# A change to a kernel

A Trainium2 kernel in raw Bass. Each change is traced through the code before it is run; then its result is given, and at the end why.

## The kernel

This version passes the check below.

~~~python
from contextlib import ExitStack
import concourse.bass as bass
from concourse import mybir
F32 = mybir.dt.float32
F32R = mybir.dt.float32r
I32 = mybir.dt.int32
ALU = mybir.AluOpType
ACT = mybir.ActivationFunctionType
AX = mybir.AxisListType.X
D = 128
S = 128
HD = 8
HEADS = 16
GRP = 4
UNIT = 8
SEQ = 2
T = SEQ * S
HID_T = 3
VW = HD + 1
PW = 2 * VW
NQK = 3
EPS = 1e-5
W_SCALE = 1.0 / 127.0
SCORE_SCALE = float(HD) ** -0.5
DMA = 16
K, Q = 0, 1
SLOTS = {K: ((0, 2), (1,)), Q: ((0, 1), (2,))}
MAX_ROWS = slice(3, 128, 16)
def build(nc, x, ctx_T, w_qk, w_vo, columns, bo, w_gu, w_dn, out):
    NB = x.shape[0]
    BT = NB * SEQ
    NU = BT * 2
    with ExitStack() as stack:
        def sb(name, shape, dt=F32):
            return stack.enter_context(nc.sbuf_tensor(name, shape, dt))
        totals = {}
        def sem(name, total):
            s = stack.enter_context(nc.semaphore(name))
            totals[s] = total
            return s
        def wait(eng, s, count):
            count = min(count, totals[s])
            if count > 0:
                eng.wait_ge(s, count)
        def has(m):
            return 0 <= m < NB
        gu_int = sb("gu_int", [D, 2, HID_T, D], I32)
        dn_int = sb("dn_int", [D, HID_T, D], I32)
        wqkT = sb("wqkT", [D, 2, D])
        wvoT = sb("wvoT", [D, 2, D])
        guT = sb("guT", [D, 2, HID_T, D])
        dnT = sb("dnT", [D, HID_T, D])
        ident = sb("ident", [D, D])
        cols = sb("cols", [D, 5])
        bv_wide = sb("bv_wide", [D, D])
        bo_all = sb("bo_all", [D, D])
        tanh_g = sb("tanh_g", [D, 2])
        out_bias = sb("out_bias", [D, D])
        ones_rows = sb("ones_rows", [32, GRP * T], F32R)
        zero_rows = sb("zero_rows", [32, GRP * T], F32R)
        x_all = sb("x_all", [S, NB, SEQ, D])
        c_all = sb("c_all", [D, NB, T])
        stats = sb("stats", [S, 2, 2, 6])
        var_eps = sb("var_eps", [S, 2, SEQ])
        neg_half = sb("neg_half", [S, SEQ])
        rstd = sb("rstd", [S, 2, SEQ])
        xn = sb("xn", [S, SEQ, D])
        xnT = sb("xnT", [D, 2, T])
        qk_hi = sb("qk_hi", [D, 2, 2, T], F32R)
        qk_lo = sb("qk_lo", [D, 2, 2, T], F32R)
        rows = {K: sb("k_rows", [D, NQK, GRP, T], F32R), Q: sb("q_rows", [D, NQK, GRP, T], F32R)}
        v_ones = sb("v_ones", [S, 2, SEQ, HEADS, PW])
        neg_max = sb("neg_max", [S, SEQ, D])
        neg_max_T = sb("neg_max_T", [HEADS, SEQ, 2, S], F32R)
        probs = sb("probs", [S, 2, UNIT, S])
        o_raw = sb("o_raw", [D, T])
        o_inv = sb("o_inv", [S, HEADS])
        o_tok = sb("o_tok", [S, D])
        oT = sb("oT", [D, S])
        xn2 = sb("xn2", [S, SEQ, D])
        xn2T = sb("xn2T", [D, T])
        th = sb("th", [D, HID_T, T])
        up = sb("up", [D, HID_T, T])
        gated = sb("gated", [D, HID_T, T])
        hT = sb("hT", [D, HID_T, T])
        def banks(name, n=1):
            return stack.enter_context(nc.psum_tensor(name, [128, n * 512], F32))
        ps_m = banks("ps_m", 2)
        ps_s = banks("ps_s", 2)
        ps_o = banks("ps_o")
        ps_t = banks("ps_t")
        ps_a = banks("ps_a")
        ps_b = banks("ps_b")
        ffn_bank = [ps_b, ps_a, ps_a]
        x_loaded = [sem(f"x_loaded{m}", DMA) for m in range(NB)]
        c_loaded = [sem(f"c_loaded{m}", DMA) for m in range(NB)]
        w_qk_in = sem("w_qk_in", DMA)
        cols_in = sem("cols_in", DMA)
        w_vo_in = sem("w_vo_in", DMA)
        bo_in = sem("bo_in", DMA)
        w_ffn_in = sem("w_ffn_in", 2 * DMA)
        ones_landed = sem("ones_landed", NQK * DMA)
        zero_landed = sem("zero_landed", NB * DMA)
        spread = {K: sem("k_spread", 3 * NB * DMA), Q: sem("q_spread", 3 * NB * DMA)}
        max_landed = [sem(f"max_landed{b}", NB * 2 * DMA) for b in range(SEQ)]
        stored = sem("stored", NB * DMA)
        ident_set = sem("ident_set", 3)
        rows_set = sem("rows_set", 2)
        neg_max_set = sem("neg_max_set", 1)
        v_cleared = sem("v_cleared", 1)
        v_ones_set = sem("v_ones_set", 2)
        o_cleared = sem("o_cleared", 1)
        tanh_ready = sem("tanh_ready", 1)
        wo_ready = sem("wo_ready", 1)
        bv_set = sem("bv_set", 1)
        bias_summed = sem("bias_summed", 1)
        bias_ready = sem("bias_ready", 1)
        gu_w_ready = sem("gu_w_ready", 1)
        dn_w_ready = sem("dn_w_ready", 1)
        max_scored = sem("max_scored", NU)
        scored = sem("scored", NU)
        av_done = sem("av_done", NU)
        max_turned = sem("max_turned", BT)
        o_turned = sem("o_turned", BT)
        otok_turned = sem("otok_turned", BT)
        proj_done = sem("proj_done", BT)
        xn_turned = sem("xn_turned", NB)
        kq_done = sem("kq_done", 2 * NB)
        v_done = sem("v_done", NB)
        xn2_turned = sem("xn2_turned", NB)
        gu_done = sem("gu_done", NB * HID_T)
        down_done = sem("down_done", NB)
        exp_done = sem("exp_done", NU)
        nm_hi_ready = sem("nm_hi_ready", BT)
        o_raw_ready = sem("o_raw_ready", BT)
        oT_ready = sem("oT_ready", BT)
        v_ready = sem("v_ready", NB)
        xnT_ready = sem("xnT_ready", NB)
        hi_ready = sem("hi_ready", 2 * NB)
        xn2T_ready = sem("xn2T_ready", NB)
        up_ready = sem("up_ready", NB * HID_T)
        th_ready = sem("th_ready", NB * HID_T)
        max_done = sem("max_done", NU)
        nm_lo_ready = sem("nm_lo_ready", BT)
        lo_ready = sem("lo_ready", 2 * NB)
        stats_done = [sem("stats1_done", NB), sem("stats2_done", NB)]
        o_inv_done = sem("o_inv_done", BT)
        o_tok_ready = sem("o_tok_ready", BT)
        x1_ready = sem("x1_ready", BT)
        x2_ready = sem("x2_ready", NB)
        gated_done = sem("gated_done", NB * HID_T)
        var_ready = [sem("var1_ready", NB), sem("var2_ready", NB)]
        rstd_done = [sem("rstd1_done", NB), sem("rstd2_done", NB)]
        centred = [sem("centred1", NB), sem("centred2", NB)]
        xn_ready = sem("xn_ready", NB)
        xn2_ready = sem("xn2_ready", NB)
        res_ready = sem("res_ready", NB)
        h_ready = sem("h_ready", NB * HID_T)
        FIRST, LAST = -3, NB + 2
        block = stack.enter_context(nc.Block())
        @block.sync
        def _(sp):
            def load(m):
                if has(m):
                    sp.dma_start(x_all[:, m], x[m]).then_inc(x_loaded[m], DMA)
                    sp.dma_start(c_all[:, m], ctx_T[m]).then_inc(c_loaded[m], DMA)
            def store(m):
                if has(m):
                    wait(sp, x2_ready, m + 1)
                    sp.dma_start(out[m], x_all[:, m]).then_inc(stored, DMA)
            def place_maxima(m, b):
                if has(m):
                    wait(sp, nm_hi_ready, 2 * m + b + 1)
                    wait(sp, nm_lo_ready, 2 * m + b + 1)
                    for part in range(2):
                        at = 3 + 16 * part
                        sp.dma_start(rows[Q][at:128:32, m % NQK, :, b * S:(b + 1) * S].bitcast(F32),
                                     neg_max_T[:, b, part, :].bitcast(F32)).then_inc(max_landed[b], DMA)
            def spread_rows(m, w, part):
                if has(m):
                    wait(sp, (hi_ready, lo_ready)[part], 2 * m + w + 1)
                    src = (qk_hi, qk_lo)[part]
                    for slot in SLOTS[w][part]:
                        sp.dma_start(rows[w][slot:128:4, m % NQK].bitcast(F32),
                                     src[:, m % 2, w, :].bitcast(F32)).then_inc(spread[w], DMA)
            def clear_max_rows(m):
                if has(m) and m >= NQK:
                    wait(sp, scored, 4 * (m - NQK + 1))
                    sp.dma_start(rows[Q][MAX_ROWS, m % NQK].bitcast(F32),
                                 zero_rows[0:UNIT, :].bitcast(F32)).then_inc(zero_landed, DMA)
            def step(n):
                place_maxima(n, 1)
                load(n + 5)
                place_maxima(n + 1, 0)
                spread_rows(n + 2, K, 0)
                spread_rows(n + 2, Q, 0)
                spread_rows(n + 2, K, 1)
                spread_rows(n + 2, Q, 1)
                clear_max_rows(n + 2)
                store(n - 2)
            sp.dma_start(x_all[:, 0], x[0]).then_inc(x_loaded[0], DMA)
            sp.dma_start(wqkT[:, :, :], w_qk).then_inc(w_qk_in, DMA)
            sp.dma_start(cols[:, :], columns).then_inc(cols_in, DMA)
            sp.dma_start(c_all[:, 0], ctx_T[0]).then_inc(c_loaded[0], DMA)
            load(1)
            sp.wait_ge(rows_set, 2)
            for j in range(NQK):
                sp.dma_start(rows[K][3:128:4, j].bitcast(F32), ones_rows[:, :].bitcast(F32)
                             ).then_inc(ones_landed, DMA)
                sp.dma_start(rows[Q][3:128:4, j].bitcast(F32), zero_rows[:, :].bitcast(F32)
                             ).then_inc(zero_landed, DMA)
            sp.dma_start(wvoT[:, :, :], w_vo).then_inc(w_vo_in, DMA)
            sp.dma_start(bo_all[:, :], bo.partition_broadcast(D)).then_inc(bo_in, DMA)
            sp.dma_start(gu_int[:, :, :, :], w_gu).then_inc(w_ffn_in, DMA)
            sp.dma_start(dn_int[:, :, :], w_dn).then_inc(w_ffn_in, DMA)
            for n in range(FIRST, LAST + 1):
                step(n)
            sp.wait_ge(stored, NB * DMA)
        @block.gpsimd
        def _(pool):
            def normalise(which, m, dst, ready):
                st = stats[:, which, m % 2, :].rearrange("p (b k) -> p b k", k=3)
                wait(pool, stats_done[which], m + 1)
                pool.tensor_scalar(var_eps[:, which, :], st[:, :, 2], 1.0 / D, EPS, ALU.mult, ALU.add
                                   ).then_inc(var_ready[which], 1)
                pool.tensor_tensor(dst[:, :, :], x_all[:, m], st[:, :, 1].unsqueeze(2).to_broadcast([S, SEQ, D]),
                                   ALU.subtract).then_inc(centred[which], 1)
                wait(pool, var_ready[which], m + 1)
                pool.tensor_tensor(rstd[:, which, :], var_eps[:, which, :], neg_half[:, :], ALU.pow
                                   ).then_inc(rstd_done[which], 1)
                wait(pool, rstd_done[which], m + 1)
                wait(pool, centred[which], m + 1)
                pool.tensor_tensor(dst[:, :, :], dst[:, :, :],
                                   rstd[:, which, :].unsqueeze(2).to_broadcast([S, SEQ, D]),
                                   ALU.mult).then_inc(ready, 1)
            def normalise_inputs(m):
                if has(m):
                    wait(pool, xn_turned, m)
                    normalise(0, m, xn, xn_ready)
            def normalise_x1(m):
                if has(m):
                    wait(pool, xn2_turned, m)
                    normalise(1, m, xn2, xn2_ready)
            def add_bias(m):
                if has(m):
                    wait(pool, bias_ready, 1)
                    pool.tensor_tensor(x_all[:, m], x_all[:, m],
                                       out_bias[:, :].unsqueeze(1).to_broadcast([S, SEQ, D]),
                                       ALU.add).then_inc(res_ready, 1)
            def hidden(m, third):
                if has(m):
                    wait(pool, gated_done, HID_T * m + third + 1)
                    wait(pool, up_ready, HID_T * m + third + 1)
                    wait(pool, down_done, m)
                    pool.tensor_tensor(hT[:, third, :], gated[:, third, :], up[:, third, :],
                                       ALU.mult).then_inc(h_ready, 1)
            def step(n):
                hidden(n - 2, 0)
                hidden(n - 2, 1)
                normalise_x1(n - 1)
                hidden(n - 2, 2)
                normalise_inputs(n + 4)
                add_bias(n + 1)
            pool.memset(ident[:, :], 0.0).then_inc(ident_set, 1)
            pool.wait_ge(ident_set, 1)
            pool.affine_select(out=ident[:, :], in_=ident[:, :], compare_op=ALU.not_equal, fill=1.0, base=0,
                               pattern=[[-1, D]], channel_multiplier=1).then_inc(ident_set, 1)
            pool.memset(neg_half[:, :], -0.5).then_inc(ident_set, 1)
            pool.wait_ge(ident_set, 3)
            normalise_inputs(0)
            for n in range(FIRST, LAST + 1):
                step(n)
        @block.vector
        def _(dve):
            def row_stats(which, m):
                if has(m):
                    if which == 0:
                        wait(dve, x_loaded[m], DMA)
                    else:
                        wait(dve, x1_ready, SEQ * (m + 1))
                    wait(dve, (xn_ready, xn2_ready)[which], m - 1)
                    dve.bn_stats(stats[:, which, m % 2, :], x_all[:, m].rearrange("p b d -> p d b")
                                 ).then_inc(stats_done[which], 1)
            def row_maxima(m, t):
                if has(m):
                    u, b, e = 4 * m + t, t // 2, 1 - t % 2
                    wait(dve, max_scored, u + 1)
                    wait(dve, max_turned, 2 * (m - 1) + b + 1)
                    dve.tensor_reduce(neg_max[:, b, e * UNIT:(e + 1) * UNIT],
                                      ps_m[:, :].rearrange("p (h k) -> p h k", h=UNIT),
                                      AX, ALU.max, negate=True).then_inc(max_done, 1)
            def maxima_low(m, b):
                if has(m):
                    wait(dve, nm_hi_ready, 2 * m + b + 1)
                    dve.tensor_tensor(neg_max_T[:, b, 1, :], ps_t[0:HEADS, 0:S],
                                      neg_max_T[:, b, 0, :].bitcast(F32), ALU.subtract
                                      ).then_inc(nm_lo_ready, 1)
            def low_part(m, w):
                if has(m):
                    wait(dve, hi_ready, 2 * m + 2)
                    dve.scalar_tensor_tensor(out=qk_lo[:, m % 2, w, :], in0=ps_b[:, T * w:T * (w + 1)],
                                             scalar=cols[:, w:w + 1], in1=qk_hi[:, m % 2, w, :].bitcast(F32),
                                             op0=ALU.add, op1=ALU.subtract).then_inc(lo_ready, 1)
            def first_residual(m, b):
                if has(m):
                    wait(dve, proj_done, 2 * m + b + 1)
                    wait(dve, res_ready, m + 1)
                    dve.tensor_tensor(x_all[:, m, b, :], ps_t[:, 0:D], x_all[:, m, b, :],
                                      ALU.add).then_inc(x1_ready, 1)
            def second_residual(m):
                if has(m):
                    wait(dve, down_done, m + 1)
                    dve.tensor_tensor(x_all[:, m], ps_a[:, 0:T].rearrange("p (s d) -> p s d", s=SEQ),
                                      x_all[:, m], ALU.add).then_inc(x2_ready, 1)
            def normalise(m, b):
                if has(m):
                    s = 2 * m + b
                    o_v = ps_t[:, 0:T].rearrange("p (h w) -> p h w", w=32)
                    both = [ps_t[:, :].ap[0], [32, UNIT], [VW, 2]]
                    den = bass.AP(ps_t[:, :].tensor, HD, both)
                    num = bass.AP(ps_t[:, :].tensor, 0, [*both, [1, HD]])
                    wait(dve, o_turned, s + 1)
                    dve.reciprocal(o_inv[:, :].rearrange("p (h i) -> p h i", i=2), den).then_inc(o_inv_done, 1)
                    wait(dve, o_inv_done, s + 1)
                    wait(dve, otok_turned, s)
                    dve.tensor_tensor(o_tok[:, :].rearrange("p (h i d) -> p h i d", i=2, d=HD), num,
                                      o_inv[:, :].rearrange("p (h i) -> p h i", i=2).unsqueeze(3).to_broadcast(
                                          [S, UNIT, 2, HD]), ALU.mult).then_inc(o_tok_ready, 1)
            def gate(m, third):
                if has(m):
                    c = HID_T * m + third
                    wait(dve, th_ready, c + 1)
                    wait(dve, h_ready, c - 2)
                    dve.scalar_tensor_tensor(out=gated[:, third, :], in0=th[:, third, :], scalar=1.0,
                                             in1=ffn_bank[third][:, 0:T], op0=ALU.add,
                                             op1=ALU.mult).then_inc(gated_done, 1)
            def step(n):
                maxima_low(n, 1)
                row_maxima(n + 1, 0)
                normalise(n - 1, 1)
                gate(n - 2, 0)
                row_stats(0, n + 4)
                row_maxima(n + 1, 1)
                first_residual(n - 1, 1)
                gate(n - 2, 1)
                maxima_low(n + 1, 0)
                low_part(n + 2, K)
                low_part(n + 2, Q)
                row_maxima(n + 1, 2)
                row_stats(1, n - 1)
                normalise(n, 0)
                gate(n - 2, 2)
                row_maxima(n + 1, 3)
                first_residual(n, 0)
                second_residual(n - 2)
            dve.memset(ones_rows[:, :].bitcast(F32), 1.0).then_inc(rows_set, 1)
            dve.memset(zero_rows[:, :].bitcast(F32), 0.0).then_inc(rows_set, 1)
            row_stats(0, 0)
            step(-3)
            dve.memset(neg_max[:, :, :], 0.0).then_inc(neg_max_set, 1)
            dve.memset(v_ones[:, :, :, :, :], 0.0).then_inc(v_cleared, 1)
            dve.memset(ps_o[:, :], 0.0).then_inc(o_cleared, 1)
            dve.wait_ge(v_cleared, 1)
            for i in range(2):
                dve.memset(v_ones[:, :, :, i:HEADS:2, i * VW + HD], 1.0).then_inc(v_ones_set, 1)
            dve.wait_ge(cols_in, DMA)
            step(-2)
            dve.tensor_copy(bv_wide[:, :], cols[:, 2:3].to_broadcast([D, D])).then_inc(bv_set, 1)
            dve.wait_ge(w_vo_in, DMA)
            dve.wait_ge(tanh_ready, 1)
            dve.tensor_scalar(wvoT[:, 1, :], wvoT[:, 1, :], tanh_g[:, 0:1], None, ALU.mult).then_inc(wo_ready, 1)
            dve.wait_ge(bias_summed, 1)
            dve.wait_ge(bo_in, DMA)
            dve.scalar_tensor_tensor(out=out_bias[:, :], in0=bo_all[:, :], scalar=tanh_g[:, 0:1], in1=ps_s[:, 0:D],
                                     op0=ALU.mult, op1=ALU.add).then_inc(bias_ready, 1)
            dve.wait_ge(neg_max_set, 1)
            step(-1)
            dve.wait_ge(w_ffn_in, 2 * DMA)
            dve.tensor_scalar(dnT[:, :, :], dn_int[:, :, :], tanh_g[:, 1:2], 0.5 * W_SCALE, ALU.mult, ALU.mult
                              ).then_inc(dn_w_ready, 1)
            for n in range(FIRST + 3, LAST + 1):
                step(n)
        @block.scalar
        def _(act):
            def exponentials(n, t):
                if has(n):
                    u = 4 * n + t
                    wait(act, scored, u + 1)
                    wait(act, av_done, u - 1)
                    act.activation(probs[:, u % 2, :, :], ps_s[:, :].rearrange("p (h q) -> p h q", h=UNIT),
                                   ACT.Exp, scale=SCORE_SCALE).then_inc(exp_done, 1)
            def maxima_high(m, b):
                if has(m):
                    wait(act, max_turned, 2 * m + b + 1)
                    act.copy(neg_max_T[:, b, 0, :], ps_t[0:HEADS, 0:S]).then_inc(nm_hi_ready, 1)
            def high_part(m, w):
                if has(m):
                    wait(act, kq_done, 2 * m + 2)
                    act.activation(qk_hi[:, m % 2, w, :], ps_b[:, T * w:T * (w + 1)], ACT.Identity,
                                   bias=cols[:, w:w + 1]).then_inc(hi_ready, 1)
            def copy_values(m, b):
                if has(m):
                    s = 2 * m + b
                    wait(act, av_done, 2 * (s + 1))
                    wait(act, o_turned, s)
                    act.copy(o_raw[:, :], ps_o[:, 0:T]).then_inc(o_raw_ready, 1)
            def copy_output(m, b):
                if has(m):
                    s = 2 * m + b
                    wait(act, otok_turned, s + 1)
                    wait(act, proj_done, s)
                    act.copy(oT[:, :], ps_t[:, 0:S]).then_inc(oT_ready, 1)
            def copy_v(m):
                if has(m):
                    wait(act, v_done, m + 1)
                    wait(act, av_done, 4 * (m - 1))
                    dst = v_ones[:, m % 2]
                    act.copy(bass.AP(dst.tensor, dst.offset, [dst.ap[0], [2 * PW, SEQ * HEADS // 2], [PW + VW, 2],
                                                              [1, HD]]),
                             ps_o[:, 0:T].rearrange("p (h i d) -> p h i d", i=2, d=HD)).then_inc(v_ready, 1)
            def copy_inputs(m):
                if has(m):
                    wait(act, xn_turned, m + 1)
                    act.copy(xnT[:, m % 2], ps_b[:, T:2 * T]).then_inc(xnT_ready, 1)
            def copy_xn2(m):
                if has(m):
                    wait(act, xn2_turned, m + 1)
                    act.copy(xn2T[:, :], ps_b[:, 0:T]).then_inc(xn2T_ready, 1)
            def up_and_tanh(m, third):
                if has(m):
                    c = HID_T * m + third
                    wait(act, gu_done, c + 1)
                    wait(act, h_ready, c - 2)
                    act.copy(up[:, third, :], ffn_bank[third][:, T:2 * T]).then_inc(up_ready, 1)
                    act.activation(th[:, third, :], ffn_bank[third][:, 0:T], ACT.Tanh, scale=0.5).then_inc(th_ready, 1)
            def step(n):
                copy_xn2(n - 2)
                copy_inputs(n + 2)
                maxima_high(n, 1)
                copy_values(n - 1, 1)
                exponentials(n, 0)
                up_and_tanh(n - 2, 0)
                exponentials(n, 1)
                copy_output(n - 1, 1)
                up_and_tanh(n - 2, 1)
                maxima_high(n + 1, 0)
                high_part(n + 2, K)
                copy_values(n, 0)
                high_part(n + 2, Q)
                exponentials(n, 2)
                up_and_tanh(n - 2, 2)
                copy_v(n + 1)
                exponentials(n, 3)
                copy_output(n, 0)
            act.wait_ge(cols_in, DMA)
            act.activation(tanh_g[:, :], cols[:, 3:5], ACT.Tanh).then_inc(tanh_ready, 1)
            step(-3)
            step(-2)
            act.wait_ge(v_ones_set, 2)
            step(-1)
            act.wait_ge(w_ffn_in, 2 * DMA)
            act.activation(guT[:, :, :, :], gu_int[:, :, :, :], ACT.Copy, scale=W_SCALE
                           ).then_inc(gu_w_ready, 1)
            for n in range(FIRST + 3, LAST + 1):
                step(n)
        @block.tensor
        def _(pe):
            def maxima_score(m, t, g):
                b, e = t // 2, 1 - t % 2
                for rr in range(2):
                    r = 32 * (2 * e + rr)
                    mm = pe.matmul(ps_m[:, 512 * rr + S * g:512 * rr + S * (g + 1)],
                                   rows[Q][r:r + 32, m % NQK, g, b * S:(b + 1) * S],
                                   rows[K][r:r + 32, m % NQK, g, b * S:(b + 1) * S], start=True, stop=True)
                if g == GRP - 1:
                    mm.then_inc(max_scored, 1)
            def score(m, t, g):
                b, e = t // 2, t % 2
                for rr in range(2):
                    r = 32 * (2 * e + rr)
                    mm = pe.matmul(ps_s[:, 512 * rr + S * g:512 * rr + S * (g + 1)],
                                   rows[K][r:r + 32, m % NQK, g, b * S:(b + 1) * S],
                                   rows[Q][r:r + 32, m % NQK, g, b * S:(b + 1) * S], start=True, stop=True)
                if g == GRP - 1:
                    mm.then_inc(scored, 1)
            def scores(n, t):
                if has(n + 1):
                    if t == 0:
                        for w in (K, Q):
                            wait(pe, spread[w], 3 * DMA * (n + 2))
                        wait(pe, zero_landed, DMA * (n + 2))
                    wait(pe, max_done, 4 * (n + 1) + t)
                if has(n):
                    if t % 2 == 0:
                        wait(pe, max_landed[t // 2], 2 * DMA * (n + 1))
                    wait(pe, exp_done, 4 * n + t)
                for g in range(GRP):
                    if has(n + 1):
                        maxima_score(n + 1, t, g)
                    if has(n):
                        score(n, t, g)
            def values(n, t):
                if has(n):
                    b, e, u = t // 2, t % 2, 4 * n + t
                    wait(pe, exp_done, u + 1)
                    if t == 0:
                        wait(pe, v_ready, n + 1)
                    elif t == 2:
                        wait(pe, v_ready, n + 2)
                    if e == 0:
                        wait(pe, o_raw_ready, 2 * n + b)
                    for i in range(2):
                        for c in range(GRP):
                            h = 2 * c + i
                            mm = pe.matmul(ps_o[32 * c:32 * c + PW, S * e:S * (e + 1)],
                                           v_ones[:, n % 2, b, UNIT * e + h, :], probs[:, u % 2, h, :],
                                           start=(i == 0), stop=(i == 1))
                    mm.then_inc(av_done, 1)
            def turn_maxima(m, b):
                if has(m):
                    s = 2 * m + b
                    wait(pe, max_done, 2 * (s + 1))
                    wait(pe, x1_ready, s - 2)
                    wait(pe, nm_lo_ready, s)
                    pe.transpose(ps_t[:, 0:S], neg_max[:, b, :], ident[:, :]).then_inc(max_turned, 1)
            def turn_values(m, b):
                if has(m):
                    s = 2 * m + b
                    wait(pe, o_raw_ready, s + 1)
                    wait(pe, nm_lo_ready, s + 3)
                    wait(pe, x1_ready, s)
                    for e in range(2):
                        mm = pe.transpose(ps_t[:, S * e:S * (e + 1)], o_raw[:, S * e:S * (e + 1)], ident[:, :])
                    mm.then_inc(o_turned, 1)
            def turn_output(m, b):
                if has(m):
                    wait(pe, o_tok_ready, 2 * m + b + 1)
                    pe.transpose(ps_t[:, 0:S], o_tok[:, :], ident[:, :]).then_inc(otok_turned, 1)
            def project_output(m, b):
                if has(m):
                    wait(pe, oT_ready, 2 * m + b + 1)
                    pe.matmul(ps_t[:, 0:D], oT[:, :], wvoT[:, 1, :], start=True, stop=True).then_inc(proj_done, 1)
            def project_v(m):
                if has(m):
                    wait(pe, c_loaded[m], DMA)
                    wait(pe, o_cleared, 1)
                    wait(pe, o_raw_ready, SEQ * m - 1)
                    for s in range(SEQ):
                        mm = pe.matmul(ps_o[:, D * s:D * (s + 1)], c_all[:, m, S * s:S * (s + 1)], wvoT[:, 0, :],
                                       start=True, stop=True)
                    mm.then_inc(v_done, 1)
            def project(m, w):
                if has(m):
                    if w == K:
                        wait(pe, c_loaded[m], DMA)
                        wait(pe, gated_done, HID_T * (m - 4) + 1)
                    wait(pe, xnT_ready, m + 1)
                    src = c_all[:, m] if w == K else xnT[:, m % 2]
                    pe.matmul(ps_b[:, T * w:T * (w + 1)], wqkT[:, w, :], src, start=True, stop=True
                              ).then_inc(kq_done, 1)
            def turn_inputs(m):
                if has(m):
                    wait(pe, xn_ready, m + 1)
                    wait(pe, lo_ready, 2 * m)
                    for s in range(SEQ):
                        mm = pe.transpose(ps_b[:, T + S * s:T + S * (s + 1)], xn[:, s, :], ident[:, :])
                    mm.then_inc(xn_turned, 1)
            def turn_xn2(m):
                if has(m):
                    wait(pe, xn2_ready, m + 1)
                    wait(pe, lo_ready, 2 * (m + 4))
                    for s in range(SEQ):
                        mm = pe.transpose(ps_b[:, S * s:S * (s + 1)], xn2[:, s, :], ident[:, :])
                    mm.then_inc(xn2_turned, 1)
            def gate_and_up(m, third):
                if has(m):
                    c = HID_T * m + third
                    if third == 0:
                        wait(pe, xn2T_ready, m + 1)
                        wait(pe, xnT_ready, m + 5)
                    elif third == 1:
                        wait(pe, x2_ready, m)
                    else:
                        wait(pe, gated_done, c)
                    for w in range(2):
                        mm = pe.matmul(ffn_bank[third][:, T * w:T * (w + 1)], guT[:, w, third, :], xn2T[:, :],
                                       start=True, stop=True)
                    mm.then_inc(gu_done, 1)
            def down(m):
                if has(m):
                    wait(pe, h_ready, HID_T * (m + 1))
                    for s in range(SEQ):
                        for c in range(HID_T):
                            mm = pe.matmul(ps_a[:, D * s:D * (s + 1)], hT[:, c, S * s:S * (s + 1)], dnT[:, c, :],
                                           start=(c == 0), stop=(c == HID_T - 1))
                    mm.then_inc(down_done, 1)
            def step(n):
                values(n - 1, 3)
                scores(n, 0)
                turn_values(n - 1, 1)
                gate_and_up(n - 2, 0)
                values(n, 0)
                scores(n, 1)
                turn_output(n - 1, 1)
                gate_and_up(n - 2, 1)
                project(n + 2, K)
                project_output(n - 1, 1)
                project(n + 2, Q)
                turn_maxima(n + 1, 0)
                values(n, 1)
                scores(n, 2)
                turn_values(n, 0)
                gate_and_up(n - 2, 2)
                project_v(n + 1)
                values(n, 2)
                scores(n, 3)
                turn_output(n, 0)
                down(n - 2)
                project_output(n, 0)
                turn_inputs(n + 3)
                turn_xn2(n - 1)
                turn_maxima(n + 1, 1)
            pe.wait_ge(ident_set, 2)
            step(-3)
            pe.wait_ge(w_qk_in, DMA)
            step(-2)
            pe.wait_ge(bv_set, 1)
            pe.wait_ge(wo_ready, 1)
            pe.matmul(ps_s[:, 0:D], bv_wide[:, :], wvoT[:, 1, :], start=True, stop=True).then_inc(bias_summed, 1)
            pe.wait_ge(bias_ready, 1)
            pe.wait_ge(ones_landed, NQK * DMA)
            pe.wait_ge(v_ones_set, 2)
            step(-1)
            pe.wait_ge(gu_w_ready, 1)
            pe.wait_ge(dn_w_ready, 1)
            pe.wait_ge(o_cleared, 1)
            for n in range(FIRST + 3, LAST + 1):
                step(n)
def laid_out(x, ctx_1024, g_xattn, g_ffn, L0_xattn_Wq, L0_xattn_bq, L0_xattn_Wk, L0_xattn_bk, L0_xattn_Wv, L0_xattn_bv,
             L0_xattn_Wo, L0_xattn_bo, L0_ffn_w_gate, L0_ffn_w_up, L0_ffn_w_down):
    import numpy as np
    def spread(a):
        return a.reshape(GRP, GRP, HD, -1).transpose(0, 2, 1, 3).reshape(D, -1)
    def thirds(w):
        return w.T.reshape(D, 1, HID_T, D)
    return {
        "x": x.reshape(-1, SEQ, S, D).transpose(0, 2, 1, 3),
        "ctx_T": ctx_1024.reshape(-1, SEQ, S, D).transpose(0, 3, 1, 2).reshape(-1, D, T),
        "w_qk": np.stack([spread(L0_xattn_Wk).T, spread(L0_xattn_Wq).T], 1),
        "w_vo": np.stack([L0_xattn_Wv.T, L0_xattn_Wo.T], 1),
        "columns": np.concatenate([spread(L0_xattn_bk), spread(L0_xattn_bq), L0_xattn_bv.reshape(D, 1),
                                   np.repeat(g_xattn.reshape(1, 1), D, 0), np.repeat(g_ffn.reshape(1, 1), D, 0)], 1),
        "bo": L0_xattn_bo,
        "w_gu": np.concatenate([thirds(L0_ffn_w_gate), thirds(L0_ffn_w_up)], 1),
        "w_dn": L0_ffn_w_down.T.reshape(HID_T, D, D).transpose(1, 0, 2),
    }
def kernel(**inputs):
    import numpy as np
    import concourse.bacc as bacc
    from concourse.bass_utils import run_bass_kernel_spmd
    nc = bacc.Bacc("TRN2", target_bir_lowering=False, num_devices=1)
    arrays, args = {}, []
    for name, a in laid_out(**{k: np.asarray(v) for k, v in inputs.items()}).items():
        a = np.ascontiguousarray(a)
        arrays[f"in_{name}"] = a
        args.append(nc.dram_tensor(f"in_{name}", a.shape, mybir.dt.from_np(a.dtype), kind="ExternalInput").ap())
    shape = arrays["in_x"].shape
    out = nc.dram_tensor("out_x", shape, F32, kind="ExternalOutput").ap()
    build(nc, *args, out)
    result = run_bass_kernel_spmd(nc, [arrays], core_ids=[0])
    return result.results[0]["out_x"].transpose(0, 2, 1, 3).reshape(inputs["x"].shape)
~~~

## The check

Each version is built for the chip and then run in the instruction-level simulator with its race detector on. The run must end, and the outputs must be finite and agree with the reference within bounds. A version can fail by a data race, a semaphore race, a deadlock, NaN or inf, wrong values, a read of memory that it has not written, or a refusal by the build. The simulator fills memory that was never written with NaN and refuses most reads of bytes that still belong to an earlier tile.

## Change 1, to the kernel above

~~~diff
--- before.py
+++ after.py
@@ -18,7 +18,7 @@
 HID_T = 3
 VW = HD + 1
 PW = 2 * VW
-NQK = 3
+NQK = 4
 EPS = 1e-5
 W_SCALE = 1.0 / 127.0
 SCORE_SCALE = float(HD) ** -0.5
@@ -56,8 +56,7 @@
         bo_all = sb("bo_all", [D, D])
         tanh_g = sb("tanh_g", [D, 2])
         out_bias = sb("out_bias", [D, D])
-        ones_rows = sb("ones_rows", [32, GRP * T], F32R)
-        zero_rows = sb("zero_rows", [32, GRP * T], F32R)
+        zero_rows = sb("zero_rows", [UNIT, GRP * T], F32R)
         x_all = sb("x_all", [S, NB, SEQ, D])
         c_all = sb("c_all", [D, NB, T])
         stats = sb("stats", [S, 2, 2, 6])
@@ -91,7 +90,7 @@
         ps_t = banks("ps_t")
         ps_a = banks("ps_a")
         ps_b = banks("ps_b")
-        ffn_bank = [ps_b, ps_a, ps_a]
+        ffn_bank = [ps_b, ps_a, ps_b]
         x_loaded = [sem(f"x_loaded{m}", DMA) for m in range(NB)]
         c_loaded = [sem(f"c_loaded{m}", DMA) for m in range(NB)]
         w_qk_in = sem("w_qk_in", DMA)
@@ -99,13 +98,14 @@
         w_vo_in = sem("w_vo_in", DMA)
         bo_in = sem("bo_in", DMA)
         w_ffn_in = sem("w_ffn_in", 2 * DMA)
-        ones_landed = sem("ones_landed", NQK * DMA)
-        zero_landed = sem("zero_landed", NB * DMA)
-        spread = {K: sem("k_spread", 3 * NB * DMA), Q: sem("q_spread", 3 * NB * DMA)}
+        zero_landed = sem("zero_landed", (NB - NQK) * DMA)
+        spread = {K: [sem(f"k_spread{i}", 3 * NB // 2 * DMA) for i in range(2)],
+                  Q: [sem(f"q_spread{i}", 3 * NB // 2 * DMA) for i in range(2)]}
         max_landed = [sem(f"max_landed{b}", NB * 2 * DMA) for b in range(SEQ)]
         stored = sem("stored", NB * DMA)
         ident_set = sem("ident_set", 3)
-        rows_set = sem("rows_set", 2)
+        rows_set = {K: sem("k_rows_set", NQK), Q: sem("q_rows_set", NQK)}
+        zero_set = sem("zero_set", 1)
         neg_max_set = sem("neg_max_set", 1)
         v_cleared = sem("v_cleared", 1)
         v_ones_set = sem("v_ones_set", 2)
@@ -156,7 +156,7 @@
         xn2_ready = sem("xn2_ready", NB)
         res_ready = sem("res_ready", NB)
         h_ready = sem("h_ready", NB * HID_T)
-        FIRST, LAST = -3, NB + 2
+        LAST = NB + 1
         block = stack.enter_context(nc.Block())
         @block.sync
         def _(sp):
@@ -178,42 +178,45 @@
                                      neg_max_T[:, b, part, :].bitcast(F32)).then_inc(max_landed[b], DMA)
             def spread_rows(m, w, part):
                 if has(m):
+                    if m < NQK:
+                        wait(sp, rows_set[w], m + 1)
                     wait(sp, (hi_ready, lo_ready)[part], 2 * m + w + 1)
                     src = (qk_hi, qk_lo)[part]
                     for slot in SLOTS[w][part]:
                         sp.dma_start(rows[w][slot:128:4, m % NQK].bitcast(F32),
-                                     src[:, m % 2, w, :].bitcast(F32)).then_inc(spread[w], DMA)
+                                     src[:, m % 2, w, :].bitcast(F32)).then_inc(spread[w][m % 2], DMA)
             def clear_max_rows(m):
                 if has(m) and m >= NQK:
+                    wait(sp, zero_set, 1)
                     wait(sp, scored, 4 * (m - NQK + 1))
                     sp.dma_start(rows[Q][MAX_ROWS, m % NQK].bitcast(F32),
-                                 zero_rows[0:UNIT, :].bitcast(F32)).then_inc(zero_landed, DMA)
+                                 zero_rows[:, :].bitcast(F32)).then_inc(zero_landed, DMA)
             def step(n):
                 place_maxima(n, 1)
-                load(n + 5)
+                load(n + 6)
                 place_maxima(n + 1, 0)
-                spread_rows(n + 2, K, 0)
-                spread_rows(n + 2, Q, 0)
-                spread_rows(n + 2, K, 1)
-                spread_rows(n + 2, Q, 1)
-                clear_max_rows(n + 2)
+                spread_rows(n + 3, K, 0)
+                spread_rows(n + 3, Q, 0)
+                spread_rows(n + 3, K, 1)
+                spread_rows(n + 3, Q, 1)
+                clear_max_rows(n + 3)
                 store(n - 2)
             sp.dma_start(x_all[:, 0], x[0]).then_inc(x_loaded[0], DMA)
             sp.dma_start(wqkT[:, :, :], w_qk).then_inc(w_qk_in, DMA)
             sp.dma_start(cols[:, :], columns).then_inc(cols_in, DMA)
             sp.dma_start(c_all[:, 0], ctx_T[0]).then_inc(c_loaded[0], DMA)
             load(1)
-            sp.wait_ge(rows_set, 2)
-            for j in range(NQK):
-                sp.dma_start(rows[K][3:128:4, j].bitcast(F32), ones_rows[:, :].bitcast(F32)
-                             ).then_inc(ones_landed, DMA)
-                sp.dma_start(rows[Q][3:128:4, j].bitcast(F32), zero_rows[:, :].bitcast(F32)
-                             ).then_inc(zero_landed, DMA)
+            load(2)
+            load(3)
             sp.dma_start(wvoT[:, :, :], w_vo).then_inc(w_vo_in, DMA)
             sp.dma_start(bo_all[:, :], bo.partition_broadcast(D)).then_inc(bo_in, DMA)
-            sp.dma_start(gu_int[:, :, :, :], w_gu).then_inc(w_ffn_in, DMA)
-            sp.dma_start(dn_int[:, :, :], w_dn).then_inc(w_ffn_in, DMA)
-            for n in range(FIRST, LAST + 1):
+            for m in range(2):
+                spread_rows(m, K, 0)
+                spread_rows(m, K, 1)
+                spread_rows(m, Q, 0)
+                spread_rows(m, Q, 1)
+            load(4)
+            for n in range(-1, LAST + 1):
                 step(n)
             sp.wait_ge(stored, NB * DMA)
         @block.gpsimd
@@ -259,7 +262,7 @@
                 hidden(n - 2, 1)
                 normalise_x1(n - 1)
                 hidden(n - 2, 2)
-                normalise_inputs(n + 4)
+                normalise_inputs(n + 5)
                 add_bias(n + 1)
             pool.memset(ident[:, :], 0.0).then_inc(ident_set, 1)
             pool.wait_ge(ident_set, 1)
@@ -268,7 +271,12 @@
             pool.memset(neg_half[:, :], -0.5).then_inc(ident_set, 1)
             pool.wait_ge(ident_set, 3)
             normalise_inputs(0)
-            for n in range(FIRST, LAST + 1):
+            for j in range(2, NQK):
+                pool.memset(rows[Q][:, j].bitcast(F32), 0.0).then_inc(rows_set[Q], 1)
+            normalise_inputs(1)
+            normalise_inputs(2)
+            normalise_inputs(3)
+            for n in range(-1, LAST + 1):
                 step(n)
         @block.vector
         def _(dve):
@@ -339,46 +347,64 @@
                 row_maxima(n + 1, 0)
                 normalise(n - 1, 1)
                 gate(n - 2, 0)
-                row_stats(0, n + 4)
+                row_stats(0, n + 5)
                 row_maxima(n + 1, 1)
                 first_residual(n - 1, 1)
                 gate(n - 2, 1)
+                row_stats(1, n - 1)
                 maxima_low(n + 1, 0)
-                low_part(n + 2, K)
-                low_part(n + 2, Q)
+                low_part(n + 3, K)
+                low_part(n + 3, Q)
                 row_maxima(n + 1, 2)
-                row_stats(1, n - 1)
                 normalise(n, 0)
                 gate(n - 2, 2)
                 row_maxima(n + 1, 3)
                 first_residual(n, 0)
                 second_residual(n - 2)
-            dve.memset(ones_rows[:, :].bitcast(F32), 1.0).then_inc(rows_set, 1)
-            dve.memset(zero_rows[:, :].bitcast(F32), 0.0).then_inc(rows_set, 1)
+            def clear_rows(j):
+                dve.memset(rows[K][:, j].bitcast(F32), 1.0).then_inc(rows_set[K], 1)
+                dve.memset(rows[Q][:, j].bitcast(F32), 0.0).then_inc(rows_set[Q], 1)
+            clear_rows(0)
             row_stats(0, 0)
-            step(-3)
+            clear_rows(1)
+            row_stats(0, 1)
             dve.memset(neg_max[:, :, :], 0.0).then_inc(neg_max_set, 1)
+            row_stats(0, 2)
+            dve.wait_ge(cols_in, DMA)
+            low_part(0, K)
+            low_part(0, Q)
             dve.memset(v_ones[:, :, :, :, :], 0.0).then_inc(v_cleared, 1)
+            row_stats(0, 3)
+            low_part(1, K)
+            low_part(1, Q)
+            dve.wait_ge(neg_max_set, 1)
+            row_maxima(0, 0)
             dve.memset(ps_o[:, :], 0.0).then_inc(o_cleared, 1)
-            dve.wait_ge(v_cleared, 1)
-            for i in range(2):
-                dve.memset(v_ones[:, :, :, i:HEADS:2, i * VW + HD], 1.0).then_inc(v_ones_set, 1)
-            dve.wait_ge(cols_in, DMA)
-            step(-2)
             dve.tensor_copy(bv_wide[:, :], cols[:, 2:3].to_broadcast([D, D])).then_inc(bv_set, 1)
             dve.wait_ge(w_vo_in, DMA)
             dve.wait_ge(tanh_ready, 1)
             dve.tensor_scalar(wvoT[:, 1, :], wvoT[:, 1, :], tanh_g[:, 0:1], None, ALU.mult).then_inc(wo_ready, 1)
+            row_maxima(0, 1)
+            dve.wait_ge(v_cleared, 1)
+            for i in range(2):
+                dve.memset(v_ones[:, :, :, i:HEADS:2, i * VW + HD], 1.0).then_inc(v_ones_set, 1)
+            row_stats(0, 4)
+            maxima_low(0, 0)
+            low_part(2, K)
+            low_part(2, Q)
+            row_maxima(0, 2)
             dve.wait_ge(bias_summed, 1)
             dve.wait_ge(bo_in, DMA)
             dve.scalar_tensor_tensor(out=out_bias[:, :], in0=bo_all[:, :], scalar=tanh_g[:, 0:1], in1=ps_s[:, 0:D],
                                      op0=ALU.mult, op1=ALU.add).then_inc(bias_ready, 1)
-            dve.wait_ge(neg_max_set, 1)
-            step(-1)
+            row_maxima(0, 3)
+            for j in range(2, NQK):
+                dve.memset(rows[K][:, j].bitcast(F32), 1.0).then_inc(rows_set[K], 1)
+            dve.memset(zero_rows[:, :].bitcast(F32), 0.0).then_inc(zero_set, 1)
             dve.wait_ge(w_ffn_in, 2 * DMA)
             dve.tensor_scalar(dnT[:, :, :], dn_int[:, :, :], tanh_g[:, 1:2], 0.5 * W_SCALE, ALU.mult, ALU.mult
                               ).then_inc(dn_w_ready, 1)
-            for n in range(FIRST + 3, LAST + 1):
+            for n in range(LAST + 1):
                 step(n)
         @block.scalar
         def _(act):
@@ -435,7 +461,7 @@
                     act.activation(th[:, third, :], ffn_bank[third][:, 0:T], ACT.Tanh, scale=0.5).then_inc(th_ready, 1)
             def step(n):
                 copy_xn2(n - 2)
-                copy_inputs(n + 2)
+                copy_inputs(n + 3)
                 maxima_high(n, 1)
                 copy_values(n - 1, 1)
                 exponentials(n, 0)
@@ -444,24 +470,32 @@
                 copy_output(n - 1, 1)
                 up_and_tanh(n - 2, 1)
                 maxima_high(n + 1, 0)
-                high_part(n + 2, K)
+                high_part(n + 3, K)
                 copy_values(n, 0)
-                high_part(n + 2, Q)
+                high_part(n + 3, Q)
                 exponentials(n, 2)
+                copy_v(n + 1)
                 up_and_tanh(n - 2, 2)
-                copy_v(n + 1)
                 exponentials(n, 3)
                 copy_output(n, 0)
+            act.dma_start(gu_int[:, :, :, :], w_gu).then_inc(w_ffn_in, DMA)
+            act.dma_start(dn_int[:, :, :], w_dn).then_inc(w_ffn_in, DMA)
             act.wait_ge(cols_in, DMA)
             act.activation(tanh_g[:, :], cols[:, 3:5], ACT.Tanh).then_inc(tanh_ready, 1)
-            step(-3)
-            step(-2)
+            for m in range(2):
+                copy_inputs(m)
+                high_part(m, K)
+                high_part(m, Q)
+            copy_inputs(2)
+            maxima_high(0, 0)
+            high_part(2, K)
+            high_part(2, Q)
             act.wait_ge(v_ones_set, 2)
-            step(-1)
+            copy_v(0)
             act.wait_ge(w_ffn_in, 2 * DMA)
             act.activation(guT[:, :, :, :], gu_int[:, :, :, :], ACT.Copy, scale=W_SCALE
                            ).then_inc(gu_w_ready, 1)
-            for n in range(FIRST + 3, LAST + 1):
+            for n in range(LAST + 1):
                 step(n)
         @block.tensor
         def _(pe):
@@ -487,8 +521,8 @@
                 if has(n + 1):
                     if t == 0:
                         for w in (K, Q):
-                            wait(pe, spread[w], 3 * DMA * (n + 2))
-                        wait(pe, zero_landed, DMA * (n + 2))
+                            wait(pe, spread[w][(n + 1) % 2], 3 * DMA * ((n + 1) // 2 + 1))
+                        wait(pe, zero_landed, DMA * (n + 2 - NQK))
                     wait(pe, max_done, 4 * (n + 1) + t)
                 if has(n):
                     if t % 2 == 0:
@@ -553,7 +587,7 @@
                 if has(m):
                     if w == K:
                         wait(pe, c_loaded[m], DMA)
-                        wait(pe, gated_done, HID_T * (m - 4) + 1)
+                        wait(pe, gated_done, HID_T * (m - 5) + 1)
                     wait(pe, xnT_ready, m + 1)
                     src = c_all[:, m] if w == K else xnT[:, m % 2]
                     pe.matmul(ps_b[:, T * w:T * (w + 1)], wqkT[:, w, :], src, start=True, stop=True
@@ -561,14 +595,17 @@
             def turn_inputs(m):
                 if has(m):
                     wait(pe, xn_ready, m + 1)
-                    wait(pe, lo_ready, 2 * m)
+                    wait(pe, gated_done, HID_T * (m - 5))
+                    if m < 6:
+                        wait(pe, lo_ready, 2 * m)
                     for s in range(SEQ):
                         mm = pe.transpose(ps_b[:, T + S * s:T + S * (s + 1)], xn[:, s, :], ident[:, :])
                     mm.then_inc(xn_turned, 1)
             def turn_xn2(m):
                 if has(m):
                     wait(pe, xn2_ready, m + 1)
-                    wait(pe, lo_ready, 2 * (m + 4))
+                    wait(pe, gated_done, HID_T * m)
+                    wait(pe, lo_ready, 2 * (m + 5))
                     for s in range(SEQ):
                         mm = pe.transpose(ps_b[:, S * s:S * (s + 1)], xn2[:, s, :], ident[:, :])
                     mm.then_inc(xn2_turned, 1)
@@ -577,20 +614,22 @@
                     c = HID_T * m + third
                     if third == 0:
                         wait(pe, xn2T_ready, m + 1)
-                        wait(pe, xnT_ready, m + 5)
+                        wait(pe, xnT_ready, m + 6)
                     elif third == 1:
                         wait(pe, x2_ready, m)
                     else:
-                        wait(pe, gated_done, c)
+                        wait(pe, lo_ready, 2 * (m + 6))
                     for w in range(2):
                         mm = pe.matmul(ffn_bank[third][:, T * w:T * (w + 1)], guT[:, w, third, :], xn2T[:, :],
                                        start=True, stop=True)
                     mm.then_inc(gu_done, 1)
             def down(m):
                 if has(m):
-                    wait(pe, h_ready, HID_T * (m + 1))
+                    wait(pe, gated_done, HID_T * m + 2)
                     for s in range(SEQ):
                         for c in range(HID_T):
+                            if s == 0:
+                                wait(pe, h_ready, HID_T * m + c + 1)
                             mm = pe.matmul(ps_a[:, D * s:D * (s + 1)], hT[:, c, S * s:S * (s + 1)], dnT[:, c, :],
                                            start=(c == 0), stop=(c == HID_T - 1))
                     mm.then_inc(down_done, 1)
@@ -603,38 +642,51 @@
                 scores(n, 1)
                 turn_output(n - 1, 1)
                 gate_and_up(n - 2, 1)
-                project(n + 2, K)
+                project(n + 3, K)
                 project_output(n - 1, 1)
-                project(n + 2, Q)
+                project(n + 3, Q)
                 turn_maxima(n + 1, 0)
                 values(n, 1)
                 scores(n, 2)
                 turn_values(n, 0)
+                project_v(n + 1)
                 gate_and_up(n - 2, 2)
-                project_v(n + 1)
                 values(n, 2)
                 scores(n, 3)
                 turn_output(n, 0)
                 down(n - 2)
                 project_output(n, 0)
-                turn_inputs(n + 3)
+                turn_inputs(n + 4)
                 turn_xn2(n - 1)
                 turn_maxima(n + 1, 1)
             pe.wait_ge(ident_set, 2)
-            step(-3)
+            turn_inputs(0)
             pe.wait_ge(w_qk_in, DMA)
-            step(-2)
+            for m in range(2):
+                project(m, K)
+                project(m, Q)
+                if m == 0:
+                    turn_inputs(1)
+            scores(-1, 0)
+            turn_inputs(2)
             pe.wait_ge(bv_set, 1)
             pe.wait_ge(wo_ready, 1)
             pe.matmul(ps_s[:, 0:D], bv_wide[:, :], wvoT[:, 1, :], start=True, stop=True).then_inc(bias_summed, 1)
+            scores(-1, 1)
+            project(2, K)
+            project(2, Q)
+            turn_maxima(0, 0)
+            scores(-1, 2)
+            project_v(0)
+            scores(-1, 3)
+            turn_inputs(3)
+            turn_maxima(0, 1)
             pe.wait_ge(bias_ready, 1)
-            pe.wait_ge(ones_landed, NQK * DMA)
             pe.wait_ge(v_ones_set, 2)
-            step(-1)
-            pe.wait_ge(gu_w_ready, 1)
-            pe.wait_ge(dn_w_ready, 1)
-            pe.wait_ge(o_cleared, 1)
-            for n in range(FIRST + 3, LAST + 1):
+            for n in range(LAST + 1):
+                if n == 2:
+                    pe.wait_ge(gu_w_ready, 1)
+                    pe.wait_ge(dn_w_ready, 1)
                 step(n)
 def laid_out(x, ctx_1024, g_xattn, g_ffn, L0_xattn_Wq, L0_xattn_bq, L0_xattn_Wk, L0_xattn_bk, L0_xattn_Wv, L0_xattn_bv,
              L0_xattn_Wo, L0_xattn_bo, L0_ffn_w_gate, L0_ffn_w_up, L0_ffn_w_down):
~~~

### Trace

1. Diff in order.
   - `NQK` goes 3 to 4: row buffers `rows[K]`, `rows[Q]`, each 4·4·256·4 = 16 KiB per partition. `ones_rows` goes, and `zero_rows` shrinks to 8 partitions.
   - `ffn_bank` third 2 moves from `ps_a` to `ps_b`.
   - `ones_landed` goes, `zero_landed` totals (NB-NQK)·16, `spread` is split by parity, `rows_set` is split by K/Q, and `zero_set` is new.
   - Sync: loads, row spreads and row clears run one item earlier, and a prologue replaces steps -3 and -2.
   - Pool: memsets of `rows[Q]` for j=2,3; inputs normalised one item earlier.
   - Vector: unrolled prologue; `row_stats(1, n-1)` earlier; `low_part(n+3)`.
   - Scalar: FFN weight DMAs, unrolled prologue, `copy_inputs(n+3)`, `high_part(n+3)`, `copy_v` earlier.
   - Tensor: new counts in `scores`, `project`, `turn_inputs`, `turn_xn2`, `gate_and_up`, `down`; unrolled prologue; `LAST = NB + 1`.

2. Space. The row buffers grow from 24 to 32 KiB, while `ones_rows` gives back 4 KiB. The net is about +4 KiB per partition. NB is not printed, so no total can be formed.

3. Are the row buffers initialised before use? Vector sets `rows[K]`, `rows[Q]` for j=0,1 in `clear_rows`. Pool sets `rows[Q]` for j=2,3, and vector sets `rows[K]` for j=2,3. `spread_rows(m,w,..)` waits `rows_set[w] >= m+1` for m<4. For Q, can Pool's increments overtake vector's? Pool's first row memset follows `normalise_inputs(0)`, which needs `stats_done[0]`. Vector's `row_stats(0, 0)` comes after `clear_rows(0)`, so m=0 is ordered. For m=1 a count of 2 could come from `clear_rows(0)` plus Pool's j=2. However, `spread_rows(1,..)` first passes its K wait, `rows_set[K] >= 2`, and then the `lo_ready` wait of (1,K). `low_part(1,K)` follows `clear_rows(1)` on vector. The memory use is ordered, though the count itself is loosely tied to its source.

4. `spread`. PE waits `spread[w][(n+1)%2] >= 48·((n+1)//2+1)`. For item m=5: 48·3, covering items 1, 3, 5. Item 7 is projected in step 4, after `scores(4,0)`, which held that wait. That is ordered.

5. `zero_landed`. Clear m adds 16, and the wait for item m is 16·(m-3). Item 4 waits 16, item 5 waits 32. Clear 5 is issued after `lo_ready` of item 5, which comes from PE step 2, whereas item 4's wait stands in PE step 3. So clears 4 and 5 can both be in flight. The Trainium skill, on why a DMA increments by 16, warns that two DMAs sharing a semaphore can satisfy a wait early. The earlier code, however, issued three `zero_landed` DMAs back to back and waited for 16 at `scores(-1,0)`. It passed the check with that shape, so the check probably does not report it. On the chip it remains a hazard.

6. `ps_b` in a middle step n=4, with item 7 projected and FFN item 2.
   - `gate_and_up(2,0)` fills the bank after `xn2T_ready >= 3` and `xnT_ready >= 8`, so the transposes of item 7 and xn2 item 2 have been copied out.
   - `project(7,K)` waits `gated_done >= 3·2+1 = 7`, so gate (2,0) has read.
   - `gate_and_up(2,2)` waits `lo_ready >= 2·8 = 16`, so item 7's K and Q are drained. Gate (2,0) was already awaited by `project(7,K)`.
   - `turn_inputs(8)` waits `gated_done >= 9`, and `turn_xn2(3)` waits 9. The middle trips are covered.

7. What replaces the removed `wait(pe, gated_done, c)` when `project(n+3)` no longer runs, that is n ≥ NB-3? The remaining line is `wait(pe, lo_ready, 2 * (m + 6))`, clipped by `min(count, totals[s])` to 2·NB. For n ≤ NB-1, `turn_values(n,0)` waits `x1_ready >= 2n`. Vector issues `first_residual(n-1,1)` after `gate(n-2,0)`, so those steps are ordered by accident.

8. Step n=NB, FFN item m=NB-2. `has(n)` is false, so `values(n,0)`, `values(n,1)`, `values(n,2)`, `scores`, `turn_values(n,0)` and `turn_maxima` vanish. Between thirds 0 and 2 PE has `turn_output(NB-1,1)`, waiting `o_tok_ready`. Vector raises that before `gate(m,0)`. `project_output` waits `oT_ready`, which ACT raises after `up_and_tanh(m,0)`; that covers ACT's reads only. Nothing orders `gate(m,0)`'s read of `ps_b[:, 0:T]` before `gate_and_up(m,2)` writes it.

9. Step n=NB+1, m=NB-1. PE runs `gate_and_up(m,0)`, then `gate_and_up(m,1)` with `x2_ready >= NB-1` (raised for item NB-2 in the previous step), then `gate_and_up(m,2)` with `lo_ready >= 2·NB`, met long before. `turn_output` and `project_output` are absent. The third-2 matmuls write all of `ps_b[:, 0:512]` right behind the third-1 matmuls. ACT meanwhile reads `ffn_bank[0][:, T:2T]` and `[0:T]` for third 0, and vector reads `in1=ffn_bank[0]`. ACT waits `gu_done >= c+1`, which gives PE no back edge. The Trainium skill's PSUM page says a TensorE write and a ScalarE or VectorE read on one bank × quadrant at once is a collision. This is unordered on every schedule, and likely overlapping in fact.

10. `ps_a`. `down` now waits `gated_done >= 3m+2`, so third 1 is drained, then `h_ready` per chunk. Third 1 of the next item waits `x2_ready >= m+1`. Both are in order.

11. Prologue. PE does `turn_inputs(0)`, projects item 0, `turn_inputs(1)` (`lo_ready >= 2`), projects item 1, `scores(-1,0)`, `turn_inputs(2)` (`lo_ready >= 4`). Vector gives lo 0 and lo 1 before `row_maxima(0,0)`. The bias matmul uses `ps_s` before step 0's scores, which stand behind `bias_ready`. `project_v(0)` waits `o_cleared`. No cycle appears.

12. Weighing. The missing wait on `gated_done` for third 2 leaves two accesses to `ps_b` unordered in the last two steps. The loose `zero_landed` count comes earlier in the run, but has a tolerated precedent. A lost third of the last item could also give wrong values, but the detector should stop first on the bank. The forecast is a data race on `ps_b`.

Verdict before the run: it fails with a data race (chance of passing: 4 in 100).

### Result

The version failed with a semaphore race.

~~~text
SemaphoreRace: PE (I-3232) waits for semaphore $137 zero_landed >= 16, which can be met by SP (I-160) (incremented it to 16) and also by SP (I-183) (incremented it to 32): on hardware the wait may pass after either.
~~~

## Trying a fix

Step 5 found it: item 4's wait, `zero_landed >= 16` at PE I-3232, can count SP I-183, item 5's clear, instead of I-160. A semaphore per parity separates them. Steps 8 and 9 (`ps_b`) and step 3 (loose `rows_set[Q]`) get their missing waits too.

~~~diff
--- before.py
+++ after.py
@@ -99,5 +99,5 @@
         bo_in = sem("bo_in", DMA)
         w_ffn_in = sem("w_ffn_in", 2 * DMA)
-        zero_landed = sem("zero_landed", (NB - NQK) * DMA)
+        zero_landed = [sem(f"zero_landed{i}", (NB - NQK) // 2 * DMA) for i in range(2)]
         spread = {K: [sem(f"k_spread{i}", 3 * NB // 2 * DMA) for i in range(2)],
                   Q: [sem(f"q_spread{i}", 3 * NB // 2 * DMA) for i in range(2)]}
@@ -191,5 +191,5 @@
                     wait(sp, scored, 4 * (m - NQK + 1))
                     sp.dma_start(rows[Q][MAX_ROWS, m % NQK].bitcast(F32),
-                                 zero_rows[:, :].bitcast(F32)).then_inc(zero_landed, DMA)
+                                 zero_rows[:, :].bitcast(F32)).then_inc(zero_landed[m % 2], DMA)
             def step(n):
                 place_maxima(n, 1)
@@ -272,4 +272,5 @@
             pool.wait_ge(ident_set, 3)
             normalise_inputs(0)
+            pool.wait_ge(rows_set[Q], 2)
             for j in range(2, NQK):
                 pool.memset(rows[Q][:, j].bitcast(F32), 0.0).then_inc(rows_set[Q], 1)
@@ -523,5 +524,5 @@
                         for w in (K, Q):
                             wait(pe, spread[w][(n + 1) % 2], 3 * DMA * ((n + 1) // 2 + 1))
-                        wait(pe, zero_landed, DMA * (n + 2 - NQK))
+                        wait(pe, zero_landed[(n + 1) % 2], DMA * ((n + 1 - NQK) // 2 + 1))
                     wait(pe, max_done, 4 * (n + 1) + t)
                 if has(n):
@@ -619,4 +620,5 @@
                         wait(pe, x2_ready, m)
                     else:
+                        wait(pe, gated_done, c - 1)
                         wait(pe, lo_ready, 2 * (m + 6))
                     for w in range(2):
~~~

Clear 6 needs item 6's projection, which PE issues after item 4's wait, so one parity never overlaps; items 4 and 5 each wait 16. The totals need an even NB, as `spread` already does. `gated_done >= c - 1` covers gate (m,0), issued without needing third 2, and Pool's wait needs only vector's first clears, so no cycle appears. One more semaphore is used. A further hidden fault is the main risk. Chance of passing: 85 in 100.

The patched version passed the check.

The run confirms the parity split, which cures the `zero_landed` fault and keeps the one-item lead; the patched version was not run on a chip. The waits on `gated_done` and `rows_set[Q]` were not tested alone. "missing waits too" is false for `rows_set[Q]`: item 1's `lo_ready` needs `normalise_inputs(1)`, after Pool's memsets, so all four increments precede SP's wait. Pool's added wait is more order than needed.

## Why change 1 failed

The rule for a wait on at least a count of DMA increments: an increment that it did not count, and that the waiting engine does not already know landed, must be ordered after the wait, or after the increments that it counted. Before the change, `project(m, K)` stood behind `scores(m - 2, 0)`, which had waited for item m-1, so one clear was outstanding. After the change, `project(m, K)` stands behind `scores(m - 3, 0)`, which waited only for item m-2, so the clears of items m-1 and m can both be outstanding.

A chip is exposed too. The Trainium skill's DMA page says HWDGE posts 16 − k at once. With 8 partitions as the slowest dimension, k is 8, so two clears in flight can reach 16 with no data landed. Actual damage needs clear 4 to be late (not run).

The trace in hindsight. Step 5 went wrong. It found the exact pair, then dropped it because the prologue's three `zero_landed` DMAs had passed. The two shapes were assumed equal.

In the old code PE first waits `spread[w]` for item 0. Those DMAs are issued on SP after all three zero DMAs, which likely satisfied the checker. In the new code item 4's spreads are issued before clear 4, so they cover neither clear. Comparing `project(n + 2, K)` with `project(n + 3, K)` against `scores(n, 0)` shows the loss.

Step 3 asked whether Pool's increments can overtake vector's, but missed that they all come before SP's wait for item 1.

The `ps_b` hazard of steps 8 and 9 stands in the failing version's code, though no run reported it. The patched version waits for it. Step 12 was wrong to expect the detector to stop first on the bank: the run stopped on the `zero_landed` count that step 5 had excused.

To carry over. When a change issues a DMA earlier, check each wait on its semaphore that does not count it: unless the waiting engine already knows its increment landed, that increment must still be ordered after that wait, or after the increments that the wait counts. A passing burst elsewhere on that semaphore is no precedent until the order around both has been compared.
